# A change to a kernel

A Trainium2 kernel in raw Bass. Each change is traced through the code before it is run; then its result is given, and at the end why.

## The inputs

From the reference program:

~~~python
kernel_name = 'mk_seq_postln_d4_jaxref_r8_ac17f0'
~~~

The reference program's inputs, by name, type and shape:

~~~text
L0_attn_x: float32 [8, 256, 128]
L0_attn_ig_w: float32 [8, 16, 16]
L0_attn_ig_b: float32 [8, 16]
L0_attn_ag_w: float32 [8, 16, 16]
L0_attn_ag_b: float32 [8, 16]
L0_attn_a_param: float32 [128]
L0_ffn_wqkv: float32 [2, 128, 1536]
L0_ffn_q_scale: float32 [2, 64]
L0_ffn_k_scale: float32 [2, 64]
L0_ffn_wo: float32 [2, 512, 128]
L0_ffn_ln_g: float32 [2, 128]
L0_ffn_ln_b: float32 [2, 128]
L0_ffn_w1: float32 [2, 128, 682]
L0_ffn_b1: float32 [2, 682]
L0_ffn_w2: float32 [2, 341, 128]
L0_ffn_b2: float32 [2, 128]
L1_attn_W_in: float32 [128, 512]
L1_attn_conv_w: float32 [256, 1, 4]
L1_attn_conv_b: float32 [256]
L1_attn_W_xproj: float32 [256, 33]
L1_attn_w_dt: float32 [256]
L1_attn_b_dt: float32 [256]
L1_attn_A_log: float32 [256, 16]
L1_attn_D_param: float32 [256]
L1_attn_W_out: float32 [256, 128]
L1_ffn_w_router: float32 [128, 32]
L1_ffn_w_gate: float32 [32, 128, 128]
L1_ffn_w_up: float32 [32, 128, 128]
L1_ffn_w_down: float32 [32, 128, 128]
L2_attn_la_wqs: float32 [16, 128, 64]
L2_attn_la_wks: float32 [16, 128, 64]
L2_attn_la_wvs: float32 [16, 128, 64]
L2_attn_la_pw: float32 [1024, 128]
L2_attn_la_pb: float32 [128]
L2_attn_la_g: float32 [128]
L2_attn_la_b: float32 [128]
L2_attn_lf_w1: float32 [128, 512]
L2_attn_lf_b1: float32 [512]
L2_attn_lf_w2: float32 [512, 128]
L2_attn_lf_b2: float32 [128]
L2_attn_lf_g: float32 [128]
L2_attn_lf_b: float32 [128]
L2_attn_sa_wqs: float32 [16, 128, 64]
L2_attn_sa_wks: float32 [16, 128, 64]
L2_attn_sa_wvs: float32 [16, 128, 64]
L2_attn_sa_pw: float32 [1024, 128]
L2_attn_sa_pb: float32 [128]
L2_attn_sa_g: float32 [128]
L2_attn_sa_b: float32 [128]
L2_attn_pf_w1: float32 [128, 512]
L2_attn_pf_b1: float32 [512]
L2_attn_pf_w2: float32 [512, 128]
L2_attn_pf_b2: float32 [128]
L2_attn_pf_g: float32 [128]
L2_attn_pf_b: float32 [128]
L2_ffn_router_w: float32 [8, 128]
L2_ffn_rg: float32 [8, 128, 512]
L2_ffn_ru: float32 [8, 128, 512]
L2_ffn_rd: float32 [8, 512, 128]
L2_ffn_sg: float32 [128, 1024]
L2_ffn_su: float32 [128, 1024]
L2_ffn_sd: float32 [1024, 128]
L3_attn_w_qkv: float32 [128, 384]
L3_attn_w_o: float32 [128, 128]
L3_attn_log_xi: float32 [16]
L3_ffn_weight: float32 [128, 128]
L3_ffn_alpha: float32 [1]
L3_ffn_bias: float32 [128]
~~~

## The kernel

This version passes the check below. Parts that the changes do not touch are left out, as marked.

~~~python
from collections import namedtuple
from contextlib import ExitStack
import numpy as np
import concourse.bass as bass
from concourse import mybir
F32 = mybir.dt.float32
I32 = mybir.dt.int32
BF16 = mybir.dt.bfloat16
ALU = mybir.AluOpType
ACT = mybir.ActivationFunctionType
AX = mybir.AxisListType
P = 128
B, L, D = 8, 256, 128
T = B * L
NT = T // P
TPB = L // P
# ... lines 17 to 19 left out
WIN, LH, LDH = 64, 8, 64
INNER = LH * LDH
# ... lines 22 to 24 left out
QK_SCALE = 8.0
DIN, NS, NCONV = 2 * D, 16, 4
XP = 2 * NS + 1
E1, C1 = 32, (5 * T + 4 * 32 - 1) // (4 * 32)
E2, C2, IR, IS = 8, 5 * T // (4 * 8), 4 * D, 8 * D
# ... lines 30 to 35 stand in the diff
class Signal:
    def __init__(self, sem, per, past=0):
        self.sem, self.per, self.past = sem, per, past
    def at(self, i, c):
        return i * self.per + (self.past + c + 1)
# ... lines 41 to 48 left out
    sem = lambda name: net.for_good.enter_context(nc.semaphore(name))
    net.for_good = ExitStack()
    net.pools = ([sem(f"other_signal_{k}") for k in range(OTHER_SIGNALS)], net.pool)
    net.stage = 0
# ... lines 53 to 66 left out
    for sem in pool:
        sp.sem_inc(sem, 1)
def tables():
    f = np.float32
    out = {"ident": np.eye(P, dtype=f), "ones": np.ones((P, P), f)}
    half = np.arange(0, LDH, 2).astype(f)
    inv = (f(1.0) / f(10000.0) ** (half / f(LDH))).astype(f)
    t = np.arange(L).astype(f)
    fr = np.concatenate([t[:, None] * inv[None]] * 2, -1).astype(f)
    base = ((half + f(0.4 * LDH)) / f(1.4 * LDH)).astype(f)
    power = ((t - L // 2) / f(WIN // 2)).astype(f)
    sc = np.concatenate([base[None] ** power[:, None]] * 2, -1).astype(f)
    sign = np.where(np.arange(LDH) < LDH // 2, f(-1), f(1))
    rope = np.stack([np.cos(fr) * sc, np.sin(fr) * sc * sign, np.cos(fr) / sc, np.sin(fr) / sc * sign], 1)
    out["rope"] = rope.reshape(TPB, P, 4, LDH).transpose(1, 0, 2, 3).astype(f)
# ... lines 82 to 89 left out
    out["pick2"] = (p[:, None] % 8 % 4 == np.arange(4)[None]) * (p[:, None] % LDH < 8).astype(f)
# ... lines 91 to 101 left out
    at, off = {}, 0
    for n, a in tables().items():
        at[n] = (off, a.shape[1])
# ... lines 105 to 107 left out
def norm_dve(dve, s, n, i, y, turned=True):
# ... lines 109 to 122 left out
def norm_apply(dve, s, n, i, y, turned=True):
# ... lines 124 to 126 left out
    if n.keep:
        dve.wait_ge(s.kept.sem, s.kept.at(i, 0))
# ... lines 129 to 132 left out
def norm_pool(pool, s, n, i):
    norm_rstd(pool, s, n, i)
    if n.keep:
        pool.wait_ge(s.xn_ready.sem, s.xn_ready.at(i, 1))
        settle(pool, s)
        pool.tensor_copy(n.x_tok[:, bass.ds(i * L, L)], n.xn[:, :, :].rearrange("p t d -> p (t d)"))\
            .then_inc(s.kept.sem, 1)
# ... lines 140 to 154 left out
def norm_buffers(ctx, nc, net, keep=False, in_psum=True):
    sb = lambda name, shape: ctx.enter_context(nc.sbuf_tensor(net.name(name), shape, F32))
# ... lines 157 to 169 left out
def stage_recurrence(nc, net, io):
    net.locals, net.gated = [], []
    net.zero_ready = 16 * (SLOTS // 512)
    net.padded = nc.dram_tensor("padded", [SLOTS + 2 * T, ROW], F32, kind="Internal").ap()
    net.by_token = nc.dram_tensor("by_token", [2 * T + SLOTS, D], F32, kind="Internal").ap()
    G, W2 = 4, 2 * L
    with ExitStack() as ctx:
        sb = lambda name, shape: ctx.enter_context(nc.sbuf_tensor(net.name(name), shape, F32))
# ... lines 178 to 192 left out
        tok = lambda g, t: slice(g * W2 + t * P, g * W2 + (t + 1) * P)
        TPG = W2 // P
        H, W = io["L0_attn_ig_w"].shape[0:2]
        width = net.tabs.shape[1]
        by_row = lambda name: io[name].rearrange("h i j -> (h i) j")
        with nc.Block() as block:
            @block.sync
            def _(sp):
                xd = io["L0_attn_x"].rearrange("b (t p) d -> p (b t) d", p=P)
                xt3 = net.x_tok[:, :].rearrange("p (t d) -> p t d", d=D)
                sp.dma_start(net.tabs[:, 0:P], io["tables"][:, 0:P]).then_inc(s.ident_in.sem, 16)
                for g in range(G):
                    sp.dma_start(xt3[:, TPG * g:TPG * (g + 1), :], xd[:, TPG * g:TPG * (g + 1), :]).then_inc(x_in[g].sem, 16)
                sp.dma_start(net.tabs[:, P:width], io["tables"][:, P:width]).then_inc(s.rest_in.sem, 16)
# ... lines 207 to 418 left out
                stats(3)
                invert(3)
HPG = 4
PART = 32
# ... lines 423 to 429 stand in the diff
    return group(hT=sb("hT", [P, 2, L]), qsb=sb("scales", [P, DEPTH, 2, LDH]), rope=sb("rope", [P, DEPTH, TPB, 4, LDH]),
                 sq=sb("squares", [P, 2, INNER]), rc=sb("rot_cos", [P, 2, INNER]), rs=sb("rot_sin", [P, 2, INNER]),
                 rot=sb("rotated", [P, 2, 4, INNER]), ss=sb("sum_sq", [P, 4, LH]), rn=sb("inv_norm", [P, 4, LH]),
# ... lines 433 to 445 stand in the diff
    heads = lambda ap: ap.rearrange("p (h d) -> p h d", d=LDH)
    over_heads = lambda ap: ap.unsqueeze(1).to_broadcast([P, LH, ap.shape[1]])
    row = lambda y: slice(LDH * y, LDH * (y + 1))
    tok = lambda t: slice(t * P, (t + 1) * P)
    WINDOWS = ((slice(0, P), slice(0, P)), (slice(WIN, WIN + P), slice(P, P + WIN)), (slice(P, L), slice(P + WIN, L)))
    mask_of = lambda t: net.lmask16[:, tok(t)]
    def table(eng, j):
        qb = lambda x: x.unsqueeze(1).to_broadcast([P, TPB, x.shape[1]])
        scale = r.qsb[:, l, j, :]
        eng.tensor_tensor(rope[:, :, 2 * j, :], tab4[:, :, 2 * j, :], qb(scale), ALU.mult)
        eng.tensor_tensor(rope[:, :, 2 * j + 1, 0:HF], tab4[:, :, 2 * j + 1, 0:HF], qb(scale[:, HF:LDH]), ALU.mult)
        eng.tensor_tensor(rope[:, :, 2 * j + 1, HF:LDH], tab4[:, :, 2 * j + 1, HF:LDH], qb(scale[:, 0:HF]), ALU.mult).then_inc(s.tables.sem, 1)
    def runs(eng, run, mlp):
# ... lines 459 to 463 left out
        run(B - 2, 0, 1, True)
        run(B - 1, 1, 0, True, mlp)
    def on_sync(sp):
        def middle(i, p):
            sp.wait_ge(s.v_ready.sem, s.v_ready.at(i, TPB))
            sp.dma_start(v[0:WIN, p, 2, :, :], v[WIN:P, p, 0, :, :]).then_inc(s.v_mid.sem, 16)
            sp.dma_start(v[WIN:P, p, 2, :, :], v[0:WIN, p, 1, :, :]).then_inc(s.v_mid.sem, 16)
        with sp.Fori(0, B // 2) as j:
            middle(2 * j, 0)
            middle(2 * j + 1, 1)
    def clear(pool):
# ... lines 475 to 480 stand in the diff
    def tables(pool):
        table(pool, 0)
        table(pool, 1)
    def finish_early(pool, q):
        i, m = divmod(q, 4)
        pool.wait_ge(s.turned.sem, s.turned.at(i - 2, m + 1))
# ... lines 487 to 494 left out
        of = heads(rot[:, i, m, :])
        pool.tensor_tensor(of, of, rn[:, m, :].unsqueeze(2).to_broadcast([P, LH, LDH]), ALU.mult).then_inc(s.roped.sem, 1)
    def on_gpsimd(pool):
        def rotate(i, p, t, follows=True):
            if follows:
                pool.wait_ge(s.turned.sem, s.turned.at(i - 2, 2 * t + 2))
# ... lines 501 to 510 left out
            for m in (2 * t, 2 * t + 1):
                pool.wait_ge(s.added.sem, s.added.at(i, m + 1))
                of = heads(rot[:, p, m, :])
                pool.tensor_tensor(of, of, rn[:, m, :].unsqueeze(2).to_broadcast([P, LH, LDH]), ALU.mult).then_inc(s.roped.sem, 1)
# ... lines 515 to 519 left out
        if l == 0:
            for m in range(4):
                first_norms(m)
                if m == 1:
                    for k in range(2):
# ... lines 525 to 527 left out
                        pool.tensor_tensor(of, of, rn[:, k, :].unsqueeze(2).to_broadcast([P, LH, LDH]), ALU.mult).then_inc(s.roped.sem, 1)
# ... lines 529 to 534 left out
    def early_projection(pe, q):
# ... lines 536 to 539 left out
        pe.matmul(O[m % 2], hT[:, i, tok(m // 2)], net.wqkv[l][:, m % 2 * INNER:(m % 2 + 1) * INNER], start=True, stop=True).then_inc(s.qk_ps.sem, 1)
    def on_tensor(pe, mlp):
        w = net.wqkv[l]
        def project(i, p, m, to=None):
# ... lines 544 to 546 left out
            pe.matmul(to, hT[:, p, tok(t)], w[:, j * INNER:(j + 1) * INNER], start=True, stop=True).then_inc(s.qk_ps.sem, 1)
        def values(i, p, t, to=X):
            pe.wait_ge(s.qkT.sem, s.qkT.at(i, t + 3))
            pe.matmul(to[t], hT[:, p, tok(t)], w[:, 2 * INNER:3 * INNER], start=True, stop=True).then_inc(s.v_ps.sem, 1)
        def turn(i, p, m, to=X):
            pe.wait_ge(s.roped.sem, s.roped.at(i, m + 1))
            for c in range(CH):
                last = pe.transpose(to[m % 2][:, tok(c)], rot[:, p, m, tok(c)], ident)
            last.then_inc(s.turned.sem, 1)
        def highest(i, t):
            pe.wait_ge(s.qk16.sem, s.qk16.at(i, 2 * t + 2))
            if t == 1:
                pe.wait_ge(s.maxed.sem, s.maxed.at(i, 2))
            for y in range(2):
                pe.matmul(M[y], mask_of(t), net.ident16[:, :].unsqueeze(1).to_broadcast([P, CH, P]), start=True, stop=False)
            for c in range(CH):
                for keys, queries in WINDOWS[t:2 * t + 1]:
                    at = slice(queries.start - t * P, queries.stop - t * P)
                    for y in range(2):
                        last = pe.matmul(M[y][at, tok(c)], q16[row(y), c, queries], k16[row(y), c, keys], start=False, stop=(c == CH - 1))
                        if c == CH - 1 and queries.stop == (t + 1) * P:
                            last.then_inc(s.scored.sem, 1)
        def turn_top(i):
            pe.wait_ge(s.top_parts.sem, s.top_parts.at(i, 1))
            for t in range(TPB):
                last = pe.transpose(M[0][:, tok(t)], top_parts[:, t, :, :].rearrange("p y w -> p (y w)"), ident)
            last.then_inc(s.top_ps.sem, 1)
# ... lines 574 to 586 stand in the diff
                    for y in range(2):
                        done = e == 1 and queries.stop == L
                        last = pe.matmul(S[y][:, e * L + queries.start:e * L + queries.stop], kT[row(y), p, c, keys], qT[row(y), p, c, queries],
                                         start=False, stop=done)
# ... lines 591 to 597 stand in the diff
                if r == 1:
                    pe.wait_ge(s.o_ready.sem, s.o_ready.at(i, t + 1))
                for k in range(HB):
                    h = HB * r + k
                    of, at = prob[:, 2 * r + h % 2, :], (k // 2) * L
# ... lines 603 to 615 left out
        def output(i):
            pe.wait_ge(s.oT_ready.sem, s.oT_ready.at(i, TPB))
            for c in range(CH):
                last = pe.matmul(O[0][:, 0:L], net.wo[l][:, c, :], oT[:, c, :], start=(c == 0), stop=(c == CH - 1))
            last.then_inc(s.y_ready.sem, 1)
        def first_half(i, p):
            for j in range(2):
                pe.wait_ge(s.v_ready.sem, s.v_ready.at(i - 2, j + 1))
                project(i, p, j)
        def run(i, p, ahead, behind, mlp=None):
            shifted(i, p, 0)
            if mlp:
                pe.wait_ge(s.v_ready.sem, s.v_ready.at(B - 1, TPB))
# ... lines 629 to 631 left out
            shifted(i, p, 1)
            if mlp:
                mlp(-1)
            if ahead:
                for j in range(2):
                    if ahead >= 2:
                        pe.wait_ge(s.sind.sem, s.sind.at(i + 2, j + 1))
                    else:
                        pe.wait_ge(s.v_ready.sem, s.v_ready.at(i, j + 1))
# ... lines 641 to 643 left out
            if ahead >= 2:
                for j in range(2):
                    pe.wait_ge(s.qkT.sem, s.qkT.at(i + 1, j + 1))
# ... lines 647 to 652 left out
            if mlp:
                pe.wait_ge(s.exped.sem, s.exped.at(B - 1, 4))
                mlp(0)
            if ahead:
                highest(i + 1, 0)
                for j in range(2):
                    if ahead >= 2:
                        pe.wait_ge(s.sind.sem, s.sind.at(i + 2, j + 3))
                    else:
                        pe.wait_ge(s.qkT.sem, s.qkT.at(i + 1, j + 1))
# ... lines 663 to 669 left out
            if ahead == 3:
                first_half(i + 3, 1 - p)
        if l == 0:
            pe.wait_ge(net.ld_w, net.w_ready)
            own = X + O
            for m in range(4):
                project(0, 0, m, own[m])
            for m in range(3):
                pe.wait_ge(s.sind.sem, s.sind.at(0, m + 1))
                project(1, 1, m, own[m])
            turn(0, 0, 0, S)
            turn(0, 0, 1, S)
            pe.wait_ge(s.sind.sem, s.sind.at(0, 4))
            project(1, 1, 3, own[3])
            highest(0, 0)
            for j in range(2):
                pe.wait_ge(s.qkT.sem, s.qkT.at(0, j + 1))
                turn(0, 0, 2 + j, S)
            highest(0, 1)
            for t in range(TPB):
                values(0, 0, t, S)
# ... lines 691 to 694 left out
            pe.wait_ge(s.v_ready.sem, s.v_ready.at(0, 2))
        else:
# ... lines 697 to 700 left out
            for j in range(2):
                pe.wait_ge(s.qkT.sem, s.qkT.at(0, j + 1))
# ... lines 703 to 705 left out
            for t in range(TPB):
                values(0, 0, t, S)
            turn_top(0)
            for j in range(2):
                pe.wait_ge(s.qkT.sem, s.qkT.at(0, j + 3))
                project(2, 0, j)
            pe.wait_ge(s.v_ready.sem, s.v_ready.at(0, 2))
# ... lines 713 to 725 left out
    def square(act, i, m, of=X):
# ... lines 727 to 734 left out
    def on_scalar(act, mlp):
        def copy_qk16(i, m, of=X):
            act.wait_ge(s.turned.sem, s.turned.at(i, m + 1))
            to = k16 if m % 2 else q16
            act.activation(to[:, :, tok(m // 2)], of[m % 2].rearrange("p (c t) -> p c t", t=P), ACT.Copy).then_inc(s.qk16.sem, 1)
        def copy_qkT(i, p, m, of=X):
            to = kT if m % 2 else qT
            act.activation(to[:, p, :, tok(m // 2)], of[m % 2].rearrange("p (c t) -> p c t", t=P), ACT.Copy).then_inc(s.qkT.sem, 1)
# ... lines 743 to 745 left out
        def copy_v(i, p, t, of=X):
            act.wait_ge(s.v_ps.sem, s.v_ps.at(i, t + 1))
            act.activation(v[:, p, t, :, 0:LDH], heads(of[t]), ACT.Copy).then_inc(s.v_ready.sem, 1)
        def exp(i, r):
            for y in range(2):
                act.wait_ge(s.shifted.sem, s.shifted.at(i, 2 * r + y + 1))
                act.activation(prob[:, 2 * r + y, :], S[y], ACT.Exp, scale=QK_SCALE).then_inc(s.exped.sem, 1)
        def copy_output(i):
            act.wait_ge(s.y_ready.sem, s.y_ready.at(i, 0))
            for t in range(TPB):
                act.wait_ge(s.oT_ps.sem, s.oT_ps.at(i, t + 1))
                act.activation(oT[:, :, tok(t)], O[t].rearrange("p (c t) -> p c t", t=P), ACT.Copy).then_inc(s.oT_ready.sem, 1)
        def top_row_act(i):
            act.wait_ge(s.top_ps.sem, s.top_ps.at(i, 1))
            act.activation(top_row[:, :], M[0][:, 0:L], ACT.Copy, scale=-1.0).then_inc(s.top_row.sem, 1)
# ... lines 761 to 789 left out
        if l == 0:
            act.wait_ge(s.clear.sem, s.clear.at(0, 1))
# ... lines 792 to 803 left out
            copy_qk16(0, 2, S)
            copy_qk16(0, 3, S)
            copy_qkT(0, 0, 2, S)
            copy_qkT(0, 0, 3, S)
            square(act, 1, 2, O)
            copy_v(0, 0, 0, S)
            copy_v(0, 0, 1, S)
# ... lines 811 to 813 left out
        else:
# ... lines 815 to 824 left out
            copy_v(0, 0, 0, S)
            copy_v(0, 0, 1, S)
# ... lines 827 to 833 left out
    def rotate(dve, i, m, bank_of=X):
# ... lines 835 to 837 left out
        of = heads(bank_of[j])
        dve.tensor_tensor(heads(rc[:, j, :]), of, over_heads(rope[:, t, 2 * j, :]), ALU.mult)
        sin = heads(rs[:, j, :])
        dve.tensor_tensor(sin[:, :, 0:HF], of[:, :, HF:LDH], over_heads(rope[:, t, 2 * j + 1, 0:HF]), ALU.mult)
        dve.tensor_tensor(sin[:, :, HF:LDH], of[:, :, 0:HF], over_heads(rope[:, t, 2 * j + 1, HF:LDH]), ALU.mult)\
# ... lines 843 to 845 left out
    def early_rotation(dve, q):
        dve.wait_ge(s.tables.sem, s.tables.at(0, 4))
        rotate(dve, q // 4, q % 4, O)
    def on_vector(dve, mlp):
        def highest(i, t):
            for y in range(2):
                dve.wait_ge(s.scored.sem, s.scored.at(i, 2 * t + y + 1))
                dve.tensor_reduce(top[:, t, y, :], M[y].rearrange("p (c k) -> p c k", c=CH), AX.X, ALU.max).then_inc(s.maxed.sem, 1)
        def split_top(i):
            dve.wait_ge(s.maxed.sem, s.maxed.at(i, 4))
            dve.tensor_copy(top16[:, :, :, :], top[:, :, :, :]).then_inc(s.top16.sem, 1)
            dve.wait_ge(s.top16.sem, s.top16.at(i, 1))
# ... lines 858 to 863 stand in the diff
                dve.wait_ge(s.mixed.sem, s.mixed.at(i, 2 * r + t + 1))
                dve.reciprocal(inv[:, 2 * r + t, :], of[t][:, :, LDH]).then_inc(s.row_inv.sem, 1)
                if r == 0 and t == 0:
                    dve.wait_ge(s.oT_ps.sem, s.oT_ps.at(i, 0))
                dve.wait_ge(s.row_inv.sem, s.row_inv.at(i, 2 * r + t + 1))
                half = o[:, t, r * HB * LDH:(r + 1) * HB * LDH]
                dve.tensor_tensor(heads(half), of[t][:, :, 0:LDH], inv[:, 2 * r + t, :].unsqueeze(2).to_broadcast([P, HB, LDH]), ALU.mult)\
                    .then_inc(s.o_ready.sem, 1)
        def add(i):
            dve.wait_ge(s.y_ready.sem, s.y_ready.at(i, 1))
            dve.tensor_tensor(dst[:, bass.ds(i * L, L)], O[0][:, 0:L], src[:, bass.ds(i * L, L)], ALU.add).then_inc(s.x_updated.sem, 1)
        def run(i, p, ahead, behind, mlp=None):
            if ahead >= 2:
                rotate(dve, i + 2, 0)
# ... lines 878 to 885 stand in the diff
                rotate(dve, i + 2, 2)
                rotate(dve, i + 2, 3)
            if ahead:
                highest(i + 1, 0)
            normalise(i, 0)
# ... lines 891 to 899 left out
        def scale(m):
# ... lines 901 to 904 left out
            dve.tensor_tensor(of, of, rn[:, m, :].unsqueeze(2).to_broadcast([P, LH, LDH]), ALU.mult).then_inc(s.roped.sem, 1)
        if l == 0:
            dve.wait_ge(net.ld_s, net.ld_s_count)
            table(dve, 0)
            dve.wait_ge(s.tables.sem, s.tables.at(0, 2))
# ... lines 910 to 941 left out
    return group(clear=clear, tables=tables, finish_early=finish_early, early_projection=early_projection, early_shift=early_shift, early_square=early_square,
                 early_rotation=early_rotation, on_sync=on_sync, on_gpsimd=on_gpsimd, on_tensor=on_tensor, on_scalar=on_scalar, on_vector=on_vector,
                 written=written)
# ... lines 945 to 966 left out
def gated_mlp(net, s, r, l, x, final, x_ready):
# ... lines 968 to 974 left out
    tok = lambda t: slice(t * P, (t + 1) * P)
# ... lines 976 to 978 left out
    def clear(pool):
# ... lines 980 to 1141 left out
    return group(clear=clear, gpsimd_turn=gpsimd_turn, tensor_turn=tensor_turn, scalar_turn=scalar_turn, vector_turn=vector_turn,
                 written=written, banks_free=banks_free, TURNS=TURNS)
def first_layer(nc, net, io):
    with ExitStack() as ctx:
        sb = lambda name, shape: ctx.enter_context(nc.sbuf_tensor(net.name(name), shape, F32))
        sb16 = lambda name, shape: ctx.enter_context(nc.sbuf_tensor(net.name(name), shape, BF16))
        rooms = local_rooms(sb, sb16)
        mlp_rooms = gated_rooms(net, sb, rooms.prob)
        s = open_stage(nc, net, prefixed("att_", LOCAL_SPEC) + prefixed("mlp_", MLP_SPEC) + "ids:1")
        s_att0, s_mlp0 = part(s, "att_"), part(s, "mlp_")
        counted = {k: v for k, v in s_att0._asdict().items() if k not in ("clear", "tables")}
        s_att1 = s_att0._replace(**{k: v.behind(B) for k, v in counted.items()})
        counted = {k: v for k, v in s_mlp0._asdict().items() if not k.startswith("end_") and k not in ("h_clear", "both", "z_ps")}
        s_mlp1 = s_mlp0._replace(**{k: v.behind(1) for k, v in counted.items()})
        att0 = local_attention(net, s_att0, rooms, 0, *net.locals[0], None)
        mlp0 = gated_mlp(net, s_mlp0, mlp_rooms, 0, *net.gated[0], att0.written)
        att1 = local_attention(net, s_att1, rooms, 1, *net.locals[1], mlp0.written)
        mlp1 = gated_mlp(net, s_mlp1, mlp_rooms, 1, *net.gated[1], att1.written)
# ... lines 1160 to 1163 left out
        with nc.Block() as block:
            @block.sync
            def _(sp):
                for l in range(DEPTH):
                    for j, nm in enumerate(("L0_ffn_q_scale", "L0_ffn_k_scale")):
# ... lines 1169 to 1181 left out
                with nc.allow_non_contiguous_dma(reason="one number to a row"):
# ... lines 1183 to 1187 left out
            def _(pool):
                att0.clear(pool)
                pool.tensor_scalar(spare[:, :], net.tab("trash")[:, 0:KT], float(2 * T - SLOTS), None, ALU.add).then_inc(s.ids.sem, 1)
                mlp0.clear(pool)
                att0.on_gpsimd(pool)
                att1.tables(pool)
# ... lines 1194 to 1248 left out
def stage_scan(nc, net, io, xc, sz):
    with ExitStack() as ctx:
        sb = lambda name, shape: ctx.enter_context(nc.sbuf_tensor(net.name(name), shape, F32))
# ... lines 1252 to 1255 left out
        CH, PAD = 4, NCONV - 1
# ... lines 1257 to 1290 left out
        tok = lambda t: slice(t * P, (t + 1) * P)
        tiles = lambda i: range(TPB * i, TPB * (i + 1))
        with nc.Block() as block:
# ... lines 1294 to 1346 left out
            def _(pe):
# ... lines 1348 to 1371 left out
                pe.wait_ge(s.clear.sem, s.clear.at(0, 1))
# ... lines 1373 to 1386 left out
                def turn(n):
# ... lines 1388 to 1394 left out
                    last.then_inc(s.turned.sem, 1)
# ... lines 1396 to 1401 left out
                def c_row(n):
# ... lines 1403 to 1407 left out
                    pe.matmul(c_bank[:, 0:L], ident[0:XP, 1 + NS + k:2 + NS + k].to_broadcast([XP, P]), ssm[:, seq(n)], start=True, stop=True).then_inc(s.c_ps.sem, 1)
# ... lines 1409 to 1463 left out
            def _(act):
# ... lines 1465 to 1500 left out
                act.wait_ge(s.clear.sem, s.clear.at(0, 1))
# ... lines 1502 to 1530 left out
                def scale(n):
                    i, k, j = n // NS, n % NS, n // 2
                    act.wait_ge(s.turned.sem, s.turned.at(0, j + 1))
# ... lines 1534 to 1562 left out
            def _(dve):
# ... lines 1564 to 1592 left out
                last.then_inc(s.clear.sem, 1)
# ... lines 1594 to 1609 left out
                def scan(n):
                    dve.wait_ge(s.inject.sem, s.inject.at(0, n + 1))
                    dve.wait_ge(s.decay.sem, s.decay.at(0, n + 1))
                    if n >= R and by_token(n - R):
                        dve.wait_ge(s.turned.sem, s.turned.at(0, (n - R) // 2 + 1))
# ... lines 1615 to 1682 left out
def stage_switch_experts(nc, net, io):
    net.attentions, net.mlps = [], []
    with ExitStack() as ctx:
        sb = lambda name, shape, dt=F32: ctx.enter_context(nc.sbuf_tensor(net.name(name), shape, dt))
        prob, eq = (sb(k, [P, NT, E1]) for k in ("prob", "equal"))
        pre, keep = (sb(k, [P, E1, NT]) for k in ("pre", "keep"))
        hot, hot32 = sb("hot", [P, E1, NT], BF16), net.xw[:, 0:E1 * NT].rearrange("p (e t) -> p e t", e=E1)
        before, ones = (sb(k, [P, P], BF16) for k in ("before", "ones16"))
        top, tot, inv, gate, index, acc, pos, slot, offset = (sb(k, [P, NT]) for k in (
# ... lines 1692 to 1721 left out
        turned = lambda m, j, c: y_flat[:, kept_at(m, j) + c * P:kept_at(m, j) + (c + 1) * P]
# ... lines 1723 to 1731 left out
        with nc.Block() as block:
            def fold(pe, m):
                row = lambda h: slice(ADK * (h % 2), ADK * (h % 2) + ADK)
# ... lines 1735 to 1781 left out
            def _(pe):
                pe.wait_ge(net.ld_w, net.w_ready)
                pe.wait_ge(s.tables.sem, s.tables.at(0, 1))
# ... lines 1785 to 1826 left out
            def _(act):
# ... lines 1828 to 1830 left out
                act.wait_ge(s.shifted.sem, s.shifted.at(0, 1))
                act.activation(prob[:, :, :], prob[:, :, :], ACT.Exp).then_inc(s.exp.sem, 1)
# ... lines 1833 to 1858 left out
            def _(dve):
# ... lines 1860 to 1865 left out
                dve.nop().then_inc(s.tables.sem, 1)
# ... lines 1867 to 1869 left out
                dve.tensor_tensor(prob[:, :, :], logits, wide(top[:, :]), ALU.subtract).then_inc(s.shifted.sem, 1)
# ... lines 1871 to 1972 left out
def attention(net, s, b, w, mask, src, dst, w_res, pb_rows, bias_bank, ready):
# ... lines 1974 to 1980 left out
    U, Z, xs, x_tok, S, A, top, tot, inv = b.U, b.Z, b.xs, b.x_tok, b.S, b.A, b.top, b.tot, b.inv
    st, mv, ve, rstd, xn, y_sb = b.st, b.mv, b.ve, b.rstd, b.xn, b.y_sb
    bank, ident = net.bank, net.tab("ident")
    def items(k, first, last):
        here = [] if last and k + 1 >= K else [("u", k + 1, g) for g in range(5)]
        if not (first and k < 2):
            here.append(("n", k - 2, 0))
        at = 5 * (k + 1) if first and k < 2 else 6 * k + 3 if k < K else 6 * (K - 1) + 4 + k - K
        return [(at + d, *item) for d, item in enumerate(here)]
# ... lines 1990 to 2024 left out
    def on_tensor(pe, scores_free, while_z, while_norm):
# ... lines 2026 to 2034 left out
        def turn(i, first, last):
            for k in range(K):
# ... lines 2037 to 2039 left out
                pe.wait_ge(s.shifted.sem, s.shifted.at(i, k))
# ... lines 2041 to 2043 left out
                last_ins.then_inc(s.scored.sem, 1)
# ... lines 2045 to 2080 left out
    def on_scalar(act, while_norm):
        def turn(i, first, last):
            for k in range(K):
# ... lines 2084 to 2090 left out
                act.wait_ge(s.shifted.sem, s.shifted.at(i, k + 1))
                act.activation(S[:, :, :], S[:, :, :], ACT.Exp, scale=ADK ** -0.5).then_inc(s.exped.sem, 1)
# ... lines 2093 to 2102 left out
    def on_vector(dve):
        def turn(i, first, last):
            for k in range(K + 1 if last else K):
                behind = not (first and k == 0)
                if k < K:
                    scores = bank[2][:, :].rearrange("p (h q) -> p h q", h=AH)
                    dve.wait_ge(s.scored.sem, s.scored.at(i, k + 1))
                    if mask is not None:
                        dve.tensor_tensor(S[:, :, :], scores, mask.unsqueeze(1).to_broadcast([P, AH, NL]), ALU.add).then_inc(s.masked.sem, 1)
# ... lines 2112 to 2115 left out
                    dve.tensor_tensor(S[:, :, :], scores, per_head(top[:, :]), ALU.subtract).then_inc(s.shifted.sem, 1)
                    dve.wait_ge(s.exped.sem, s.exped.at(i, k + 1))
                    dve.tensor_reduce(tot[:, :], S[:, :, :], AX.X, ALU.add).then_inc(s.total.sem, 1)
                    dve.wait_ge(s.total.sem, s.total.at(i, k + 1))
                    dve.reciprocal(inv[:, :], tot[:, :]).then_inc(s.inv.sem, 1)
                    dve.wait_ge(s.inv.sem, s.inv.at(i, k + 1))
                    dve.tensor_tensor(S[:, :, :], S[:, :, :], per_head(inv[:, :]), ALU.mult).then_inc(s.prob.sem, 1)
                    dve.wait_ge(s.prob.sem, s.prob.at(i, k + 1))
                    dve.transpose(A[:, k % 2, :], S[:, :, :].rearrange("p h q -> p (h q)")).then_inc(s.probT.sem, 1)
# ... lines 2125 to 2165 left out
    tok = lambda t: slice(t * P, (t + 1) * P)
# ... lines 2167 to 2332 left out
def second_layer(nc, net, first, between, second, end):
    (w_la, mask_la, src_la, dst_la, load), (w_sa, mask_sa, src_sa, dst_sa, _) = first, second
    with ExitStack() as ctx:
        sb = lambda name, shape: ctx.enter_context(nc.sbuf_tensor(net.name(name), shape, F32))
        K, C = ATT_K, DI // P
        rooms = group(U=sb("U", [P, 2, AH, P]), Z=sb("Z", [P, AH, P]), xs=sb("xs", [P, K, P]), x_tok=sb("x_rows", [P, 2, D]),
                      S=sb("prob", [P, AH, NL]), A=sb("probT", [P, 2, AH * NL]), top=sb("top", [P, AH]), tot=sb("total", [P, AH]), inv=sb("inv", [P, AH]),
# ... lines 2340 to 2347 left out
        counted = {k: v for k, v in s_la._asdict().items() if k not in ("settled", "masked")}
        s_sa = s_la._replace(**{k: v.behind(T // (K * P)) for k, v in counted.items()})._replace(pb_ps=s.pb_ps, pb_rows=s.pb_rows)
        counted = {k: v for k, v in s_lf._asdict().items() if not k.startswith(("end_", "x0_", "z_", "squares"))}
# ... lines 2351 to 2359 left out
        with nc.Block() as block:
# ... lines 2361 to 2373 left out
            def _(pe):
# ... lines 2375 to 2380 left out
                def biases_kept(pe):
                    for kept in (s_la.pb_rows, s_sa.pb_rows, s_lf.b2, s_pf.b2):
                        pe.wait_ge(kept.sem, kept.at(0, 1))
# ... lines 2384 to 2410 left out
def stage_mha(nc, net, w, mask, src, dst, load=()):
# ... lines 2412 to 2417 left out
def stage_top2_experts(nc, net, io):
    with ExitStack() as ctx:
        sb = lambda name, shape, dt=F32: ctx.enter_context(nc.sbuf_tensor(net.name(name), shape, dt))
# ... lines 2421 to 2425 left out
        before, ones = (sb(k, [P, P], BF16) for k in ("before", "ones16"))
        tops, index, pos, slot, offset, acc, share = (sb(k, [P, 2, NT]) for k in ("tops", "index", "pos", "slot", "offset", "acc", "share"))
        gap, inv, rms = (sb(k, [P, NT]) for k in ("gap", "inv", "rms"))
# ... lines 2429 to 2459 left out
        with nc.Block() as block:
# ... lines 2461 to 2471 left out
            def _(pe):
                pe.wait_ge(net.ld_w3, net.w3_ready)
                def count():
                    pe.wait_ge(s.tables.sem, s.tables.at(0, 1))
# ... lines 2476 to 2543 left out
            def _(act):
# ... lines 2545 to 2553 left out
                def shared_expert(first, end):
                    for i in range(first, end):
                        for c in range(SC):
# ... lines 2557 to 2561 left out
                            if i == 1 and c == 0:
                                act.wait_ge(s.shifted.sem, s.shifted.at(0, 1))
# ... lines 2564 to 2599 left out
            def _(dve):
# ... lines 2601 to 2613 left out
                dve.nop().then_inc(s.tables.sem, 1)
# ... lines 2615 to 2636 left out
                def weights():
                    dve.wait_ge(s.rms.sem, s.rms.at(0, 1))
                    dve.tensor_tensor(gap[:, :], gap[:, :], rms[:, :], ALU.mult).then_inc(s.shifted.sem, 1)
# ... lines 2640 to 2738 left out
def decayed_attention_and_ternary(nc, net, io, out):
    with ExitStack() as ctx:
        sb = lambda name, shape: ctx.enter_context(nc.sbuf_tensor(net.name(name), shape, F32))
        sb16 = lambda name, shape: ctx.enter_context(nc.sbuf_tensor(net.name(name), shape, BF16))
        n = norm_buffers(ctx, nc, net)
        W, CH, HR = 32, RH // HPG, RDH // 2
        SPAN = L + P
# ... lines 2746 to 2752 left out
        top, top16 = sb("top", [P, TPB, HPG, CH]), sb16("top16", [P, TPB, HPG, CH])
        top_parts, top_row = sb("top_parts", [P, TPB, HPG, W]), sb16("minus_top", [P, SPAN])
        pick = sb16("pick", [P, CH])
        prob = sb("prob", [P, CH, HPG, SPAN])
        wide, inv = sb("out_wide", [P, CH, L]), sb("inv", [P, TPB, RH])
        o, oT = sb("o", [P, TPB, D]), sb("oT", [P, L])
# ... lines 2759 to 2768 left out
        S, M, X = bank[0:4], bank[4:6], bank[6:8]
# ... lines 2770 to 2772 left out
        row = lambda y: slice(W * y, W * (y + 1))
        tok = lambda t: slice(t * P, (t + 1) * P)
# ... lines 2775 to 2787 left out
        with nc.Block() as block:
# ... lines 2789 to 2864 left out
            def _(pe):
# ... lines 2866 to 2914 left out
                def shifted(i, p, c):
# ... lines 2916 to 3270 left out
def network(nc, io, out):
    at, width = table_layout()
    with ExitStack() as ctx:
        sb = lambda name, shape: ctx.enter_context(nc.sbuf_tensor(name, shape, F32))
        net = Shared()
        net.count = 0
# ... lines 3277 to 3279 left out
        net.name = name
        net.tabs = sb("tabs", [P, width])
        net.tab = lambda n: net.tabs[:, at[n][0]:at[n][0] + at[n][1]]
        net.xT, net.x_tok = sb("xT", [P, T]), sb("x_tok", [P, T])
        net.neghalf, net.eps = sb("neghalf", [P, 64]), sb("eps", [P, 64])
        net.ident16, net.lmask16, net.cmask16 = (ctx.enter_context(nc.sbuf_tensor(k, [P, w], BF16)) for k, w in (
            ("ident16", P), ("lmask16", L + P), ("cmask16", L + P)))
        net.pick16 = ctx.enter_context(nc.sbuf_tensor("pick16", [P, PART], BF16))
        net.bank = [ctx.enter_context(nc.psum_tensor(f"bank{k}", [P, 512], F32)) for k in range(8)]
        sem = lambda name: ctx.enter_context(nc.semaphore(name))
        net.ld_x, net.ld_w, net.ld_moe, net.ld_a, net.out_done = (sem(n) for n in ("ld_x", "ld_w", "ld_moe", "ld_a", "out_done"))
        net.pool = [sem(f"stage_signal_{k}") for k in range(60)]
        net.loads_sp, net.loads_moe = [], []
        net.ld_s, net.ld_s_count = sem("ld_s"), 0
        net.xw = sb("x_work", [P, T])
# ... lines 3295 to 3304 left out
        net.small = lambda key, l: small[key, l][:, :]
        net.w_in, net.w_out, net.w_xproj = sb("w_in", [P, 2 * DIN]), sb("w_out", [P, 2, D]), sb("w_xproj", [P, 2, XP])
        net.conv_w, net.conv_b, net.w_dt = sb("conv_w", [P, 2, NCONV]), sb("conv_b", [P, 2]), sb("w_dt", [1, DIN])
        net.b_dt, net.a_log, net.d_par = sb("b_dt", [P, 2]), sb("a_log", [P, 2, NS]), sb("d_par", [P, 2])
# ... lines 3309 to 3315 left out
        net.w_router = sb("w_router", [P, E1])
        net.loads_sp.append((net.w_router[:, :], io["L1_ffn_w_router"]))
        net.moe_w = [sb(f"moe_w{k}", [P, E1, P]) for k in range(3)]
        net.loads_moe = [(net.moe_w[k][:, :, :], io[nm].rearrange("e h f -> h e f"))
                         for k, nm in enumerate(("L1_ffn_w_gate", "L1_ffn_w_up", "L1_ffn_w_down"))]
        net.moved, net.stored, net.fetched, net.rows_in, net.zeroed = (sem(k) for k in ("moved", "stored", "fetched", "rows_in", "zeroed"))
        net.slots = [nc.dram_tensor(f"slots{k}", [SLOTS + (k + 1) * T, D], F32, kind="Internal").ap() for k in range(2)]
        net.slots_out = [nc.dram_tensor(f"slots_out{k}", [SLOTS, D], F32, kind="Internal").ap() for k in range(2)]
        net.zero = sb("zero", [P, 512])
        net.loads2, net.loads3 = [], []
        net.ld_w2, net.ld_w3, net.moved2, net.fetched2, net.ld_xi, net.ld_t = (
            sem(k) for k in ("ld_w2", "ld_w3", "moved2", "fetched2", "ld_xi", "ld_t"))
        net.stored2 = [sem(f"stored2_{k}") for k in range(2)]
        net.zero_ready = 16 * 2 * (SLOTS // 512)
        first_layer = ExitStack()
        fb = lambda name, shape: first_layer.enter_context(nc.sbuf_tensor(name, shape, F32))
        net.wqkv = [fb(f"wqkv{l}", [P, 3 * INNER]) for l in range(DEPTH)]
        net.wo = [fb(f"wo{l}", [P, INNER // P, D]) for l in range(DEPTH)]
# ... lines 3334 to 3336 left out
        net.gates = [fb(k, [P, P]) for k in ("ig_blocks", "ag_blocks")] + [fb(k, [P, 1]) for k in ("ig_b", "ag_b", "a_par")]
        net.w1 = [fb(f"w1_{l}", [P, 2 * HID]) for l in range(DEPTH)]
        net.w2 = [fb(f"w2_{l}", [P, len(HCH), D]) for l in range(DEPTH)]
# ... lines 3340 to 3343 left out
        net.w_ready = 16 * len(net.loads_sp)
# ... lines 3345 to 3355 left out
        net.router2, net.sg, net.su, net.sd = sb("router2", [P, E2]), sb("sg", [P, IS]), sb("su", [P, IS]), sb("sd", [P, IS // P, D])
# ... lines 3357 to 3372 left out
def second_weights(nc, net, io, scope):
    sb = lambda name, shape: scope.enter_context(nc.sbuf_tensor(name, shape, F32))
    col = lambda ap: ap.rearrange("(c p) -> p c", p=P)
    row = lambda ap: ap.rearrange("(o d) -> o d", o=1)
# ... lines 3377 to 3433 left out
~~~

## The check

Each version is built for the chip and then run in the instruction-level simulator with its race detector on. The run must end, and the outputs must be finite and agree with the reference within bounds. A version can fail by a data race, a semaphore race, a deadlock, NaN or inf, wrong values, a read of memory that it has not written, or a refusal by the build. The simulator fills memory that was never written with NaN and refuses most reads of bytes that still belong to an earlier tile.

## Change 1, to the kernel above

~~~diff
--- before.py
+++ after.py
@@ -30,6 +30,7 @@
 SLOTS = E1 * C1
 ROW = D + 1
 AH, ADK, NL, DI = 16, 64, 32, 512
+MOST = 3.0e38
 RH, RDH = 16, 8
 def group(**named):
     return namedtuple("Group", named)(**named)
@@ -423,7 +424,7 @@
 def stage_local_attention(nc, net, io, l, src, dst):
     net.locals.append((src, dst))
 LOCAL_SPEC = ("settled:0 clear:1 tables:4 h_built:1 qk_ps:4 squared:4 sums:4 clipped:4 inv_norm:4 sind:4 added:4 roped:4 "
-              "turned:4 qk16:4 qkT:4 v_ps:2 v_ready:2 v_mid:32 scored:4 maxed:4 top16:1 top_parts:1 top_ps:1 top_row:1 shifted:4 exped:4 "
+              "turned:4 qk16:4 qkT:4 v_ps:2 v_ready:2 v_mid:32 scored:4 maxed:4 top16:1 top_parts:1 top_ps:1 top_row:1 shifted:4 exped:4 kept:4 "
               "mixed:4 row_inv:4 o_ready:4 oT_ps:2 oT_ready:2 y_ready:1 x_updated:1 ")
 def local_rooms(sb, sb16):
     CH, HB = INNER // P, LH // 2
@@ -433,13 +434,13 @@
                  qT=sb("qT", [P, 2, CH, L]), kT=sb("kT", [P, 2, CH, L]), q16=sb16("q16", [P, CH, L]), k16=sb16("k16", [P, CH, L]),
                  v=sb("v", [P, 2, 3, LH, LDH + 1]), top=sb("top", [P, TPB, 2, CH]), top16=sb16("top16", [P, TPB, 2, CH]),
                  top_parts=sb("top_parts", [P, TPB, 2, LDH]), top_row=sb16("minus_top", [P, L]), pick=sb16("pick", [P, CH]),
-                 prob=sb("prob", [P, 4, 2 * L]), inv=sb("inv", [P, 4, HB]), o=sb("o", [P, TPB, INNER]), oT=sb("oT", [P, CH, L]))
+                 prob=sb("prob", [P, 4, 2 * L]), seen=sb16("seen", [P, L]), inv=sb("inv", [P, 4, HB]), o=sb("o", [P, TPB, INNER]), oT=sb("oT", [P, CH, L]))
 def local_attention(net, s, r, l, src, dst, x_ready):
     CH, HF, HB = INNER // P, LDH // 2, LH // 2
     VW = LDH + 1
     hT, rope, sq, rc, rs, rot, ss, rn = r.hT, r.rope[:, l], r.sq, r.rc, r.rs, r.rot, r.ss, r.rn
     qT, kT, q16, k16, v, top, top16 = r.qT, r.kT, r.q16, r.k16, r.v, r.top, r.top16
-    top_parts, top_row, pick, prob, inv, o, oT = r.top_parts, r.top_row, r.pick, r.prob, r.inv, r.o, r.oT
+    top_parts, top_row, pick, prob, seen, inv, o, oT = r.top_parts, r.top_row, r.pick, r.prob, r.seen, r.inv, r.o, r.oT
     bank, ident = [b[:, :] for b in net.bank], net.tab("ident")
     X, M, S, O = bank[0:2], bank[2:4], bank[4:6], bank[6:8]
     tab4 = net.tab("rope").rearrange("p (t c d) -> p t c d", t=TPB, c=4)
@@ -475,6 +476,7 @@
         pool.memset(hT[:, :, :], 0.0)
         pool.memset(top_parts[:, :, :, :], 0.0)
         pool.memset(v[:, :, 0:2, :, LDH:VW], 1.0)
+        pool.tensor_scalar(seen[:, :], net.lmask16[:, 0:L], 0.0, None, ALU.is_ge)
         pool.tensor_copy(pick[:, :], net.tab("pick2")).then_inc(s.clear.sem, 1)
         pool.wait_ge(net.ld_s, net.ld_s_count)
         table(pool, 1)
@@ -574,13 +576,12 @@
         def shifted(i, p, r):
             if r == 0:
                 pe.wait_ge(s.top_row.sem, s.top_row.at(i, 1))
-            for y in range(2):
-                pe.wait_ge(s.exped.sem, s.exped.at(i, r * (y + 1)))
-                pe.matmul(S[y], net.ident16[:, :], net.lmask16[:, 0:L].unsqueeze(1).to_broadcast([P, 2, L]), start=True, stop=False)
             for e in range(2):
                 c = 2 * r + e
                 for y in range(2):
-                    pe.matmul(S[y][:, e * L:(e + 1) * L], pick[row(y), c:c + 1].to_broadcast([LDH, P]), top_row[row(y), :], start=False, stop=False)
+                    if e == 0:
+                        pe.wait_ge(s.exped.sem, s.exped.at(i, r * (y + 1)))
+                    pe.matmul(S[y][:, e * L:(e + 1) * L], pick[row(y), c:c + 1].to_broadcast([LDH, P]), top_row[row(y), :], start=(e == 0), stop=False)
             for e in range(2):
                 c = 2 * r + e
                 for keys, queries in WINDOWS:
@@ -591,7 +592,7 @@
                         if done:
                             last.then_inc(s.shifted.sem, 1)
         def mix(i, p, r):
-            pe.wait_ge(s.exped.sem, s.exped.at(i, 2 * r + 2))
+            pe.wait_ge(s.kept.sem, s.kept.at(i, 2 * r + 2))
             if r == 0:
                 pe.wait_ge(s.v_mid.sem, s.v_mid.at(i, 32))
             for t in range(TPB):
@@ -858,6 +859,11 @@
             dve.wait_ge(s.top_ps.sem, s.top_ps.at(i, 0))
             dve.tensor_copy(top_parts[:, :, :, 0:CH], top16[:, :, :, :])
             dve.tensor_tensor(top_parts[:, :, :, CH:2 * CH], top[:, :, :, :], top16[:, :, :, :], ALU.subtract).then_inc(s.top_parts.sem, 1)
+        def keep_seen(i, r):
+            for y in range(2):
+                dve.wait_ge(s.exped.sem, s.exped.at(i, 2 * r + y + 1))
+                of = prob[:, 2 * r + y, :].rearrange("p (e q) -> p e q", e=2)
+                dve.scalar_tensor_tensor(of, of, MOST, seen[:, :].unsqueeze(1).to_broadcast([P, 2, L]), ALU.min, ALU.mult).then_inc(s.kept.sem, 1)
         def normalise(i, r):
             of = [O[t][:, 0:HB * VW].rearrange("p (h d) -> p h d", d=VW) for t in range(TPB)]
             for t in range(TPB):
@@ -878,8 +884,10 @@
                 rotate(dve, i + 2, 1)
             if mlp:
                 mlp(-2)
+            keep_seen(i, 0)
             if behind:
                 add(i - 1)
+            keep_seen(i, 1)
             if mlp:
                 mlp(-1)
             if ahead >= 2:
~~~

### Trace

1. The diff, hunk by hunk.
   - `MOST = 3.0e38` is a new constant.
   - `LOCAL_SPEC` gains `kept:4`.
   - `local_rooms` gains `seen`, [128, 256] bf16, 512 bytes per partition.
   - `local_attention` unpacks `seen`.
   - `clear` (Pool) gains a `tensor_scalar` that reads `net.lmask16[:, 0:L]` and writes `seen`.
   - `shifted` (PE) loses the mask matmul. The `exped` waits move to the e == 0 `pick` matmul, which takes `start=True`.
   - `mix` (PE) waits on `kept` in place of `exped`.
   - `keep_seen` (DVE) is new: it waits on `exped`, updates `prob` in place and increments `kept`.
   - DVE `run` calls `keep_seen(i, 0)` before `add(i - 1)` and `keep_seen(i, 1)` after it.

2. Semaphores. `kept` gets one increment per y and r, so 4 per sequence, which matches `kept:4`. `mix(i, p, 0)` waits `at(i, 2)` and `mix(i, p, 1)` waits `at(i, 4)`. For layer 1, `counted` excludes only `clear` and `tables`, so `kept` is shifted with `behind(B)`, 32 increments. In this stage only DVE increments it, in its own order. The names are prefixed `att_`, so `s.kept` in the norms is another signal. `LOCAL_SPEC` goes from 33 names to 34. The pool holds 60, but `MLP_SPEC` is left out, so whether one more fits cannot be counted.

3. `seen`: who writes it before the first read? Pool writes it ahead of `pool.tensor_copy(pick...)...then_inc(s.clear.sem, 1)`. Each Q7 core is strict FIFO on its own 16 partitions, and the copy's completion needs all eight cores, so that increment covers `seen`. DVE does not wait on `clear` in `keep_seen`, but ACT runs `act.wait_ge(s.clear.sem, s.clear.at(0, 1))` before any exp, and DVE waits on `exped`. The chain Pool, ACT, DVE closes this. Layer 1 shares the room and never rewrites it.

4. `lmask16`: is it written before Pool's new read at the top of the stage? Its writer is left out. The table load stands in `stage_recurrence` (`rest_in`), and PE in `highest(0, 0)` reads the mask with no printed wait of its own for it. `pick2` from the same tables is read just as early by the same `clear`. The printed lines show no later writer; a small risk stays.

5. Mask orientation. `highest` takes `mask_of(t)` as stationary and the identity as moving, so M[query, key] gets lmask16[key, query]. `lmask16` thus has window-relative keys on partitions and queries along the row. S has the same layout, [key, e * 256 + query], and so has `prob`, viewed as `p (e q)`. Broadcasting `seen` over e matches. An additive mask should hold 0 where allowed and a large negative elsewhere, so `is_ge` 0 gives 1 or 0, both exact in bf16. The mask table's lines are left out.

6. PSUM. S[y] is one 2 KiB bank. Take r = 0, e = 0: `start=True` clears the bits of the whole bank on all four quadrants, and columns 0:256 are overwritten. At e = 1, `start=False` finds clear bits in 256:512 and overwrites. The score matmuls then find every bit set and add. For each y the stationary rows are `row(y)` in both kinds of matmul, and S[0] and S[1] are separate banks, so two row tiles never share a bank. The Trainium skill's PSUM page gives just this idiom: a first matmul with the clearing flag, later disjoint columns without it.

7. WAR on S. For r = 0 the waits are `at(i, 0)`, all earlier exps. For r = 1 they are `at(i, 1)` before S[0] is written and `at(i, 2)` before S[1]. Each wait precedes the first write of its bank. Nothing is lost with the removed loop.

8. `prob` hazards. ACT writes, `exped` orders DVE, DVE writes, `kept` orders PE. The next `exp(i + 1, r)` waits on `shifted(i + 1, ...)`, issued on PE after `mix(i, p, r)`; matmuls complete in program order. The MLP reuses `prob` through `gated_rooms`; its waits are left out, but `keep_seen` ends before the last `mix` starts.

9. Deadlock? DVE now stops for `exp(i, 1)` before `rotate(i + 2, 2)`. PE reaches `shifted(i, p, 1)` after `shifted(i, p, 0)` and the lines between, presumably `turn_output(i - 1)`, which needs only earlier DVE results. `add(i - 1)` sits between the two calls. PE's later waits, `sind.at(i + 2, 1..2)`, need rotations 0 and 1, issued first; rotations 2 and 3 are asked for after `highest(i + 1, 0)`. In the last sequence PE issues `mlp(-1)` after `shifted(i, p, 1)` and DVE does its own after `keep_seen(i, 1)`. ACT's run is left out; a cycle would need ACT to wait for DVE's `mlp(-1)` or rotation 2 before `exp(i, 1)`. No printed line shows that.

10. Operands. `scalar_tensor_tensor` on DVE has two SBUF inputs, both from partition 0, and writes one input in place element for element. 3.0e38 lies below the fp32 maximum. Pool's `tensor_scalar` touches only SBUF. The space grows by 512 bytes.

11. Do unmasked scores overflow? Keys carry 1/sc and queries sc, so a future key 127 steps ahead is scaled by up to 0.286^(-127/32), about 144. Unit q and k, with products near 1/64, give a raw deviation near 5 there, about 39 after `QK_SCALE`. Exp overflows past 88, so a few masked entries of window 0 probably become inf in `prob`. Does that reach an output? `min` with `MOST` turns inf into 3.0e38, and times 0 gives 0, not NaN. PE reads only after `kept`, so the sums and `reciprocal` see clean values. Allowed keys have a factor of at most 1 and stay under `top`. Whether the simulator objects to an inf in an intermediate tile is not shown; the stated demand is on outputs.

12. Weighing. The riskiest access is `keep_seen` rewriting `prob` between exp and mix; `pe.wait_ge(s.kept.sem, s.kept.at(i, 2 * r + 2))` closes it. The open points are a transient inf written by exp, the unseen semaphore count and ACT's hidden order. No printed line leads to a failure, so a pass is expected, with the inf on the way as the main alternative.

Verdict before the run: it passes the check (chance of passing: 64 in 100).

### Result

The version produced NaN or inf.

~~~text
NonfiniteError: dt.float32@bank4_set:[[512, 128], [1, 512]]_acted has 4 nonfinite elements, 0.006103515625%
~~~

## Trying a fix

Step 11 already found the overflow: the 4 nonfinite elements are infs of the masked scores, written by ACT's `Exp` from `bank4`, which is `S[0]`, [128, 512]. `MOST` comes too late. The argument must be capped before `Exp`, here on ACT itself, adding no wait on DVE.

~~~diff
--- before.py
+++ after.py
@@ -425,5 +425,5 @@
     net.locals.append((src, dst))
 LOCAL_SPEC = ("settled:0 clear:1 tables:4 h_built:1 qk_ps:4 squared:4 sums:4 clipped:4 inv_norm:4 sind:4 added:4 roped:4 "
-              "turned:4 qk16:4 qkT:4 v_ps:2 v_ready:2 v_mid:32 scored:4 maxed:4 top16:1 top_parts:1 top_ps:1 top_row:1 shifted:4 exped:4 kept:4 "
+              "turned:4 qk16:4 qkT:4 v_ps:2 v_ready:2 v_mid:32 scored:4 maxed:4 top16:1 top_parts:1 top_ps:1 top_row:5 shifted:4 exped:4 kept:4 "
               "mixed:4 row_inv:4 o_ready:4 oT_ps:2 oT_ready:2 y_ready:1 x_updated:1 ")
 def local_rooms(sb, sb16):
@@ -435,5 +435,6 @@
                  v=sb("v", [P, 2, 3, LH, LDH + 1]), top=sb("top", [P, TPB, 2, CH]), top16=sb16("top16", [P, TPB, 2, CH]),
                  top_parts=sb("top_parts", [P, TPB, 2, LDH]), top_row=sb16("minus_top", [P, L]), pick=sb16("pick", [P, CH]),
-                 prob=sb("prob", [P, 4, 2 * L]), seen=sb16("seen", [P, L]), inv=sb("inv", [P, 4, HB]), o=sb("o", [P, TPB, INNER]), oT=sb("oT", [P, CH, L]))
+                 prob=sb("prob", [P, 4, 2 * L]), seen=sb16("seen", [P, L]), inv=sb("inv", [P, 4, HB]), o=sb("o", [P, TPB, INNER]), oT=sb("oT", [P, CH, L]),
+                 lift=sb("lift", [P, 1]))
 def local_attention(net, s, r, l, src, dst, x_ready):
     CH, HF, HB = INNER // P, LDH // 2, LH // 2
@@ -441,5 +442,5 @@
     hT, rope, sq, rc, rs, rot, ss, rn = r.hT, r.rope[:, l], r.sq, r.rc, r.rs, r.rot, r.ss, r.rn
     qT, kT, q16, k16, v, top, top16 = r.qT, r.kT, r.q16, r.k16, r.v, r.top, r.top16
-    top_parts, top_row, pick, prob, seen, inv, o, oT = r.top_parts, r.top_row, r.pick, r.prob, r.seen, r.inv, r.o, r.oT
+    top_parts, top_row, pick, prob, seen, inv, o, oT, lift = r.top_parts, r.top_row, r.pick, r.prob, r.seen, r.inv, r.o, r.oT, r.lift
     bank, ident = [b[:, :] for b in net.bank], net.tab("ident")
     X, M, S, O = bank[0:2], bank[2:4], bank[4:6], bank[6:8]
@@ -478,4 +479,5 @@
         pool.memset(v[:, :, 0:2, :, LDH:VW], 1.0)
         pool.tensor_scalar(seen[:, :], net.lmask16[:, 0:L], 0.0, None, ALU.is_ge)
+        pool.memset(lift[:, :], 4.0)
         pool.tensor_copy(pick[:, :], net.tab("pick2")).then_inc(s.clear.sem, 1)
         pool.wait_ge(net.ld_s, net.ld_s_count)
@@ -751,5 +753,8 @@
             for y in range(2):
                 act.wait_ge(s.shifted.sem, s.shifted.at(i, 2 * r + y + 1))
-                act.activation(prob[:, 2 * r + y, :], S[y], ACT.Exp, scale=QK_SCALE).then_inc(s.exped.sem, 1)
+                of = prob[:, 2 * r + y, :]
+                act.activation(of, S[y], ACT.Relu, bias=lift[:, 0:1], scale=-QK_SCALE).then_inc(s.top_row.sem, 1)
+                act.wait_ge(s.top_row.sem, s.top_row.at(i, 2 * r + y + 2))
+                act.activation(of, of, ACT.Exp, scale=-1.0).then_inc(s.exped.sem, 1)
         def copy_output(i):
             act.wait_ge(s.y_ready.sem, s.y_ready.at(i, 0))
~~~

`Relu` stores max(4 - 8S, 0), so `Exp` of its negative is at most 1; the common factor exp(-4) cancels in `normalise`. `top_row` counts one copy and four `Relu` results per sequence, all on ACT, so no semaphore is added. ACT issues `exp(i, 1)` before `top_row_act(i + 1)`, which keeps that count in order. Four bytes per partition are new. Likely risks are an unseen use of `top_row`, the `seen` mask's unprinted values, or a deadlock from the first change. Chance of passing: 71 in 100.

The patched version passed the check.

The pass bears out that the nonfinite values came from exponents that were too large; the patched version was not run on a chip. The patch cures the overflow and keeps the mask matmul out of `shifted`; `highest` still has its own. It costs one more activation for each `Exp`: a `Relu` and a wait on ACT now precede it. With every result at most 1, the `min` with `MOST` has nothing left to clamp. No run tested the hunks alone.

## Why change 1 failed

The rule comes from the message: an activation's result must itself be finite, whatever a later instruction does to it. Before the change, the matmul of `net.lmask16[:, 0:L]` into `S[y]` likely gave the protection: it added the mask ahead of `Exp`, while the maximum in `top_row` was taken over masked scores and bounds the allowed entries alone.

On a chip (not run) harm is unlikely: `min` with `MOST`, then a product with 0, turns inf or a large finite value into 0 before `mix`.

The trace in hindsight. Step 11 found the fault and then let it go: "a few masked entries of window 0 probably become inf in `prob`". Its factor holds on a recount: 0.286^(-127/32) is about 144.

The error is the next move, "the stated demand is on outputs", and, built on it, step 12's "No printed line leads to a failure" and its forecast of a pass. The failure list says "NaN or inf" without confining it to the outputs. The printed order was enough: `keep_seen` waits on `exped`, which `Exp` increments only after writing its result, so no clamp after that point can prevent the inf.

Step 12 did name the inf as the main alternative; having called it probable in step 11, the trace should have made it the forecast. The deciding steps 6 and 7 hold on a recount. The open points of steps 2, 4 and 9 brought no failure in the patched version, which keeps `kept`, `seen` and both `keep_seen` calls.

To carry over. When a mask moves from before an exp to after it, the maximum subtracted did not include the masked entries, and their exp can overflow, bound their exponent before the exp. A clamp placed after the exp does not stop a checker that tests each activation's result.
